# A change to a kernel

A Trainium2 kernel in raw Bass. Each change is traced through the code before it is run; then its result is given, and at the end why.

## The inputs

From the reference program:

~~~python
kernel_name = 'mk_seq_preln_d2_jaxref_r8_5a2305'
~~~

The reference program's inputs, by name, type and shape:

~~~text
L0_attn_x: float32 [8, 256, 128]
L0_attn_Wq: float32 [128, 128]
L0_attn_Wk: float32 [128, 128]
L0_attn_Wv: float32 [128, 128]
L0_attn_Wo: float32 [128, 128]
L0_attn_gate_w: float32 [8]
L0_ffn_W1: float32 [128, 512]
L0_ffn_b1: float32 [512]
L0_ffn_W2: float32 [512, 128]
L0_ffn_b2: float32 [128]
L1_attn_ln_g: float32 [128]
L1_attn_ln_b: float32 [128]
L1_attn_Wq: float32 [128, 128]
L1_attn_bq: float32 [128]
L1_attn_Wk: float32 [128, 128]
L1_attn_bk: float32 [128]
L1_attn_Wv: float32 [128, 128]
L1_attn_bv: float32 [128]
L1_ffn_w_gate: int32 [384, 128]
L1_ffn_w_up: int32 [384, 128]
L1_ffn_w_down: int32 [128, 384]
~~~

## The kernel

This version passes the check below. Parts that the changes do not touch are left out, as marked.

~~~python
from contextlib import ExitStack
import numpy as np
import concourse.bass as bass
from concourse import mybir
ALU = mybir.AluOpType
ACT = mybir.ActivationFunctionType
AX = mybir.AxisListType
F32 = mybir.dt.float32
F16 = mybir.dt.float16
BF16 = mybir.dt.bfloat16
I32 = mybir.dt.int32
U32 = mybir.dt.uint32
P = 128
B, S, D = 8, 256, 128
H, HD = 16, 8
TPB = S // P
INTER = 512
NI = INTER // P
HIDDEN = 384
NG = HIDDEN // P
HC = H // 2
LAM = 0.1
HADAMARD = 0.05
EPS = 1e-5
SCALE = 1.0 / 127.0
# ... lines 26 to 36 stand in the diff
            return ctx.enter_context(nc.sbuf_tensor(name, shape, dt))
        def sem(name):
            return ctx.enter_context(nc.semaphore(name))
        scr = [nc.dram_tensor("scr0", [B, 2, 4, P, S], F16, kind="Internal").ap(),
               nc.dram_tensor("scr1", [B, 2, 2, P, S], F16, kind="Internal").ap()]
        NS = [4, 2]
        xs = sb("xs", [P, B * TPB, D])
        W0 = sb("W0", [P, 6 * D + INTER + NI * D])
        TAB = sb("TAB", [P, 2, 2 * S])
        SM = sb("SM", [P, 4 * D + NI + 5])
        W1 = sb("W1", [P, 3 * D])
        WI = sb("WI", [P, 3 * HIDDEN], I32)
        IDF = sb("IDF", [P, P])
        MSF = sb("MSF", [P, 3, P])
        MSK = sb("MSK", [P, 3, P], BF16)
        WGU = sb("WGU", [P, 2 * HIDDEN], F16)
        WD = sb("WD", [P, NG, D])
        wq, wrq, wk, wrk, wv, wo = [W0[:, n * D:(n + 1) * D] for n in range(6)]
        wi1 = W0[:, 6 * D:6 * D + INTER]
        wi2 = W0[:, 6 * D + INTER:].rearrange("p (n d) -> p n d", n=NI)
        gate_row, b2_row, bv_row = [SM[:, n * D:(n + 1) * D] for n in range(3)]
        b1_col = SM[:, 4 * D:4 * D + NI]
        g_col, b_col, bq_col, bk_col, bqs_col = [SM[:, 4 * D + NI + n:4 * D + NI + n + 1] for n in range(5)]
        EPSC = sb("EPSC", [P, 3, TPB])
        NMN = sb("NMN", [P, 4, 2, TPB])
        NRS = sb("NRS", [P, 4, 2, TPB])
        ZO = sb("ZO", [P, 2])
        STAT = sb("STAT", [P, 4, 2, TPB, 6])
        MV = sb("MV", [P, 4, 2, TPB, 2])
        VE = sb("VE", [P, 4, 2, TPB])
        RS = sb("RS", [P, 4, 2, TPB])
        HOLD = sb("HOLD", [P, 1])
        HELD = sb("HELD", [P, H])
        HOLDA = sb("HOLDA", [P, 4, 2])
        XN = [[sb(f"XN{n}{p}", [P, TPB, D]) for p in range(2)] for n in range(4)]
        XT = [[sb(f"XT{n}{p}", [P, S]) for p in range(2)] for n in range(3)]
        XHL = [sb(f"XHL{p}", [P, 2, S], F16) for p in range(2)]
        TQ = [sb(f"TQ{p}", [P, 2, 2 * S]) for p in range(2)]
        QR = [sb(f"QR{p}", [P, 2, 2, S]) for p in range(2)]
# ... lines 76 to 78 left out
        VA = sb("VA", [P, B * TPB, D])
        VP = [sb(f"VP{p}", [P, TPB, H * 32]) for p in range(2)]
        QS = [[sb(f"QS{L}{p}", [P, H, S], F16) for p in range(2)] for L in range(2)]
        KS = [[sb(f"KS{L}{p}", [P, H, S], F16) for p in range(2)] for L in range(2)]
        PB = [sb(f"PB{n}", [P, 2 * S]) for n in range(RING)]
        NM = [sb(f"NM{p}", [P, H, 3]) for p in range(2)]
        NMB = [sb(f"NMB{p}", [P, H]) for p in range(2)]
        MT = [[sb(f"MT{p}{c}", [HC, 2, S], F16) for c in range(2)] for p in range(2)]
        OT = [[sb(f"OT{p}{c}", [P, S]) for c in range(2)] for p in range(2)]
        REC = [sb(f"REC{p}", [P, 16, 2]) for p in range(2)]
        Y = [sb(f"Y{p}", [P, TPB * D]) for p in range(2)]
        ZG = [sb(f"ZG{p}", [P, TPB * D]) for p in range(2)]
        Z = [sb(f"Z{p}", [P, TPB * D]) for p in range(2)]
        ZT = [sb(f"ZT{p}", [P, S]) for p in range(2)]
        HR = [TQ[p][:, :, :].rearrange("q a (b t) -> q (a b) t", t=S) for p in range(2)]
        TH = [sb(f"TH{j}", [P, S]) for j in range(NG)]
        GS = [sb(f"GS{j}", [P, 2 * S]) for j in range(NG)]
        GA = [sb(f"GA{j}", [P, S]) for j in range(2)]
        HG = [QR[p][:, :, :, :].rearrange("q a b t -> q (a b) t")[:, 0:NG] for p in range(2)]
        bank = [ctx.enter_context(nc.psum_tensor(f"bank{n}", [P, 512], F32)) for n in range(8)]
        SB_, TB_, VB_, MISC = bank[0:3], bank[3:5], bank[5], bank[6:8]
        s_x, s_w, s_c, s_w1, s_wi = sem("x_loaded"), sem("w0_loaded"), sem("tables_loaded"), sem("w1_loaded"), sem("wint_loaded")
        s_out = sem("out_stored")
        s_init = [[sem(f"stacks_cleared_{L}{p}") for p in range(2)] for L in range(2)]
        s_vz = sem("v_spread_cleared")
        s_msk = sem("masks_narrowed")
        s_prep = sem("weights_prepared")
# ... lines 106 to 118 left out
        s_va = [sem("v_stored_0"), sem("v_stored_1")]
        s_mul = sem("rope_products")
# ... lines 121 to 129 left out
        s_mx = [sem(f"maxima_{L}") for L in range(2)]
# ... lines 131 to 137 left out
        s_cut = sem("probs_masked")
# ... lines 139 to 149 left out
        s_gu, s_gs, s_ga, s_hg = sem("gate_up_psum"), sem("gate_up"), sem("gate_part"), sem("ffn1_hidden")
        s_zo = sem("zero_and_one")
        s_dn = sem("ffn1_psum")
        s_xo = sem("x_final")
        block = ctx.enter_context(nc.Block())
        def at(per, b, k):
            return b * per + k
        def xt_(b):
            return xs[:, bass.ds(b * TPB, TPB), :]
        def va_(b):
            return VA[:, bass.ds(b * TPB, TPB), :]
        def pairs(eng, body):
            body(0, True, False)
            with eng.Fori(1, B // 2 - 1) as i:
                body(i, False, False)
            body(B // 2 - 1, False, True)
        def phases(eng, phase):
            def body(i, first, last):
                phase(2 * i, 0, True, not first)
# ... lines 169 to 171 left out
        def _(sp):
            sp.dma_start(xs[:, :, :], x.rearrange("b (t p) d -> p (b t) d", p=P)).then_inc(s_x, 16)
            sp.dma_start(W0[:, :], w0).then_inc(s_w, 16)
            sp.dma_start(IDF[:, :], ident).then_inc(s_c, 16)
            sp.dma_start(TAB[:, :, :], tab).then_inc(s_c, 16)
            sp.dma_start(MSF[:, :, :], masks).then_inc(s_c, 16)
            sp.dma_start(SM[:, :], small).then_inc(s_c, 16)
            sp.dma_start(W1[:, :], w1).then_inc(s_w1, 16)
            sp.dma_start(WI[:, :], wint).then_inc(s_wi, 16)
            def load_stack(L, b, p, c):
                R = NS[L] * HD
                h = R // 2
                cs = slice(HC * c, HC * (c + 1))
                sq, sk = [scr[L][bass.ds(b, 1), n].rearrange("o s (d h) t -> (o s d) h t", h=H) for n in range(2)]
                for dst, src in ((QS[L][p][0:R, cs], sq[:, cs]), (QS[L][p][R:R + h, cs], sq[0:h, cs]),
                                 (KS[L][p][0:h, cs], sk[0:h, cs]), (KS[L][p][h:h + R, cs], sk[:, cs])):
# ... lines 188 to 194 stand in the diff
                            sp.wait_ge(s_st[L][c], 64)
                        load_stack(L, b, b, c)
            def store_parts(i, first, last):
                for p in range(2):
                    b = 2 * i + p
                    for n in range(2):
                        sp.wait_ge(s_lo[n], at(1, b, 1))
                        sp.dma_start(scr[0][bass.ds(b, 1), n].rearrange("o s f t -> f (o s) t"),
                                     PR[p][:, n]).then_inc(s_scr[0][p], 16)
                if first:
                    first_stacks(0, (32, 32))
            pairs(sp, store_parts)
            def load_max(L, b, p, c):
                sp.wait_ge(s_ms[L], at(2, b, c + 1))
                for n in range(2):
                    sp.dma_start(QS[L][p][MROW + n:MROW + n + 1, HC * c:HC * (c + 1), :],
                                 MT[p][c][:, n, :]).then_inc(s_mi[L][c], 16)
            def store1(b, p):
                sp.wait_ge(s_lo1, at(1, b, 1))
                for n in range(2):
                    sp.dma_start(scr[1][bass.ds(b, 1), n].rearrange("o s f t -> f (o s) t"),
                                 PR1[p][:, n]).then_inc(s_scr[1][p], 16)
            def store_out(b, p):
                sp.wait_ge(s_xo, at(1, b, 1))
                sp.dma_start(out[bass.ds(b, 1)].rearrange("o (t p) d -> p (o t) d", p=P), xt_(b)).then_inc(s_out, 16)
            for L in range(2):
                def phase(b, p, scores, tail, more=True):
                    load_max(L, b, p, 1)
                    if more:
                        sp.wait_ge(s_t[L], at(16, b, HC))
# ... lines 225 to 227 left out
                    if L == 0 and not (isinstance(b, int) and b < 2):
                        store1(b - 2, p)
                    if L == 1 and isinstance(b, int) and b == 0:
                        store1(B - 1, 1)
                    if L == 1 and not (isinstance(b, int) and b < 2):
                        store_out(b - 2, p)
                    if more:
                        sp.wait_ge(s_t[L], at(16, b, H))
# ... lines 236 to 239 left out
                if L == 1:
                    for q in range(2):
                        sp.wait_ge(s_scr[1][q], 16 * B)
                phase(1, 1, True, True)
                with sp.Fori(1, B // 2 - 1) as i:
# ... lines 245 to 248 left out
                phase(B - 2, 0, True, True, more=False)
                phase(B - 1, 1, False, True, more=False)
                if L == 0:
                    load_max(1, 0, 0, 0)
                if L == 0:
                    store1(B - 2, 0)
                else:
                    for b in range(B - 2, B):
                        store_out(b, b % 2)
            sp.wait_ge(s_out, 16 * B)
        @block.gpsimd
        def _(pool):
# ... lines 261 to 263 left out
            def clear_stack(L, p):
                pool.memset(QS[L][p][:, :, :].bitcast(U32), 0).then_inc(s_init[L][p], 1)
                pool.wait_ge(s_init[L][p], 1)
                pool.memset(KS[L][p][0:MROW].bitcast(U32), 0).then_inc(s_init[L][p], 1)
                pool.wait_ge(s_init[L][p], 2)
                pool.memset(KS[L][p][MROW:P], 1.0).then_inc(s_init[L][p], 1)
                pool.wait_ge(s_init[L][p], 3)
            pool.wait_ge(s_pool, 3)
            pool.memset(KS[0][0][MROW:P], 1.0).then_inc(s_init[0][0], 1)
            pool.wait_ge(s_init[0][0], 3)
            clear_stack(0, 1)
# ... lines 275 to 280 left out
            def rstd(n, b, p):
# ... lines 282 to 284 left out
                pool.tensor_tensor(VE[:, n, p], MV[:, n, p, :, 1], EPSC[:, 0], ALU.add).then_inc(chain, 1)
                if n:
                    pool.tensor_tensor(NMN[:, n, p], MV[:, n, p, :, 0], EPSC[:, 2], ALU.mult).then_inc(chain, 1)
                pool.wait_ge(chain, at(k, b, k // 2))
                pool.tensor_tensor(RS[:, n, p], VE[:, n, p], EPSC[:, 1], ALU.pow).then_inc(chain, 1)
                if n:
                    pool.wait_ge(chain, at(k, b, 3))
                    pool.tensor_tensor(NRS[:, n, p], NMN[:, n, p], RS[:, n, p], ALU.mult).then_inc(chain, 1)
            def rotate(b, p, first):
                if not first:
                    pool.wait_ge(s_lo[1], at(1, b, -1))
                for n in range(2):
                    pool.wait_ge(s_mul, at(2, b, n + 1))
                    pool.tensor_tensor(QR[p][:, n, 0], TQ[p][:, n, 0:S], TQ[p][:, n, S:2 * S],
                                       ALU.add).then_inc(s_rot, 1)
# ... lines 300 to 302 left out
            def stage_a(i, first, last):
                b = 2 * i
                rotate(b, 0, first)
                if not last:
                    rstd(0, b + 2, 0)
                rotate(b + 1, 1, first)
                lo_k(b, 0)
                if not last:
                    rstd(0, b + 3, 1)
                lo_k(b + 1, 1)
# ... lines 313 to 320 stand in the diff
                for e in range(2):
                    ins = pool.tensor_copy(dst[:, :, :, 40 * e:40 * e + 8],
                                           va_(b).rearrange("q t (c f d) -> q t c f d", f=2, d=HD)[:, :, :, e])
                ins.then_inc(s_vp[L], 1)
            def cut(b, p, s):
                pool.wait_ge(s_e[0], at(16, b, s + 1))
                pool.tensor_tensor(HELD[:, s:s + 1], EPSC[:, 0, 0:1], EPSC[:, 0, 0:1], ALU.add)
                pr = PB[s % RING][:, :].rearrange("q (n k) -> q n k", n=2)[:, :, 0:P]
                pool.affine_select(out=pr, in_=pr, compare_op=ALU.is_ge, fill=0.0, base=0, pattern=[[0, 2], [1, P]],
                                   channel_multiplier=-1).then_inc(s_cut, 1)
            def tail_a(c, p, s):
                if s == 2:
                    pool.wait_ge(s_y[0], at(1, c, 1))
                    gb = gate_row.rearrange("q (o d) -> q o d", o=1).to_broadcast([P, TPB, D])
                    yv = Y[p][:, :].rearrange("q (t d) -> q t d", t=TPB)
                    pool.tensor_tensor(ZG[p][:, :].rearrange("q (t d) -> q t d", t=TPB), yv, gb, ALU.mult).then_inc(s_z, 1)
                if s == 9:
                    rstd(1, c, p)
                if s == 12:
                    pool.wait_ge(s_xn[1], at(1, c, 1))
                    b2 = b2_row.rearrange("q (o d) -> q o d", o=1).to_broadcast([P, TPB, D])
                    pool.tensor_tensor(xt_(c), xt_(c), b2, ALU.add).then_inc(s_xb, 1)
# ... lines 343 to 345 left out
            def tail_e(c, p, s):
                if s == 2:
                    pool.wait_ge(s_y[1], at(1, c, 1))
                    pool.tensor_tensor(xt_(c), xt_(c), Y[p][:, :].rearrange("q (t d) -> q t d", t=TPB),
                                       ALU.add).then_inc(s_res[2], 1)
                if s == 3:
                    rstd(3, c, p)
                if s - 1 in GU:
                    j = GU.index(s - 1)
                    pool.wait_ge(s_gs, at(3, c, j + 1))
                    if j or not (isinstance(c, int) and c == 0):
                        pool.wait_ge(s_ga, at(6, c, 2 * j))
                    pool.tensor_tensor(GA[0][:, :], TH[j][:, :], GS[j][:, 0:S], ALU.mult).then_inc(s_ga, 1)
                    pool.wait_ge(s_ga, at(6, c, 2 * j + 1))
                    if j or not (isinstance(c, int) and c == 0):
                        pool.wait_ge(s_hg, at(3, c, j))
                    pool.tensor_tensor(GA[1][:, :], GA[0][:, :], GS[j][:, 0:S], ALU.add).then_inc(s_ga, 1)
            def tails(L, b, p, s):
                if L == 0:
                    if not (isinstance(b, int) and b < 1):
                        tail_a(b - 1, 1 - p, s)
                    if not (isinstance(b, int) and b < 2):
                        tail_b(b - 2, p, s)
                elif isinstance(b, int) and b == 0:
                    tail_b(B - 1, 1, s)
                else:
                    tail_e(b - 1, 1 - p, s)
            for b in range(2):
                spread_v(0, b, b)
            for L in range(2):
                def phase(b, p, scores, later):
# ... lines 377 to 382 stand in the diff
                        tails(L, b, p, s)
                phases(pool, phase)
                for s in range(H):
                    if L == 0 and s == 3:
                        pool.wait_ge(s_pv[0], 4 * B)
                        for b in range(2):
                            spread_v(1, b, b)
                    tails(L, B, 0, s)
        @block.scalar
        def _(act):
# ... lines 393 to 397 left out
            fill(QS[0][0][:, :, :].rearrange("q h t -> q (h t)").bitcast(F32), 0).then_inc(s_init[0][0], 1)
            fill(KS[0][0][0:MROW].rearrange("q h t -> q (h t)").bitcast(F32), 0).then_inc(s_init[0][0], 1)
# ... lines 400 to 404 left out
            def stage_a(i, first, last):
                for p in range(2):
                    b = 2 * i + p
                    for n in range(2):
                        act.wait_ge(s_rot, at(2, b, n + 1))
                        act.activation(QR[p][:, n, 1], QR[p][:, n, 0], ACT.Square,
                                       scale=float(np.sqrt(LAM / QSCALE)) if n == 0 else 1.0).then_inc(s_act, 1)
                    act.wait_ge(s_v[0], at(1, b, 1))
                    act.copy(va_(b), bank[4 + 3 * p][:, 0:S].rearrange("q (t d) -> q t d", t=TPB)).then_inc(s_va[0], 1)
                    if not first:
# ... lines 415 to 424 left out
            def exp(L, b, p, s):
                act.wait_ge(s_t[L], at(16, b, s + 1))
                if not (isinstance(b, int) and 4 * b + s // 4 - 1 <= 0):
# ... lines 428 to 430 left out
            def hi_max(L, b, p, c):
                act.wait_ge(s_mt[L], at(2, b, c + 1))
                act.copy(MT[p][c][:, 0], MISC[1][0:HC, 0:S]).then_inc(s_mh[L], 1)
            def normalise(n, b, p):
                act.wait_ge(s_rstd[n], at(4, b, 4))
                act.copy(HOLDA[:, n, p:p + 1], ZO[:, 0:1])
                for t in range(TPB):
                    ins = act.activation(XN[n][p][:, t], xs[:, b * TPB + t], ACT.Identity, bias=NRS[:, n, p, t:t + 1],
                                         scale=RS[:, n, p, t:t + 1])
                ins.then_inc(s_xn[n], 1)
            def evac_o(L, b, p, c):
                act.wait_ge(s_pv[L], at(4, b, 2 * c + 2))
                act.copy(OT[p][c][:, :], VB_[:, 0:S]).then_inc(s_o[L], 1)
            def tail_a(c, p, s):
                if s == 5:
                    act.wait_ge(s_zp, at(1, c, 1))
                    act.copy(ZT[p][:, :], MISC[1][:, 0:S]).then_inc(s_zt, 1)
                if s == 11:
                    normalise(1, c, p)
                if s == 13:
                    act.wait_ge(s_xtp[1], at(1, c, 1))
                    act.copy(XT[1][p][:, :], MISC[1][:, 0:S]).then_inc(s_xt[1], 1)
            def tail_b(c, p, s):
                if s in (3, 4):
                    k = s - 3
                    act.wait_ge(s_h, at(2, c, k + 1))
                    for j in range(2):
                        ins = act.activation(HR[p][:, 2 * k + j], MISC[1 - k][:, j * S:(j + 1) * S], ACT.Relu,
                                             bias=b1_col[:, 2 * k + j:2 * k + j + 1])
                    ins.then_inc(s_hr, 1)
                if s == 10:
                    normalise(2, c, p)
                if s == 12:
                    act.wait_ge(s_xtp[2], at(1, c, 1))
                    act.activation(XT[2][p][:, :], MISC[0][:, 0:S], ACT.Identity, bias=b_col,
                                   scale=g_col).then_inc(s_xt[2], 1)
                if s == 14:
                    act.wait_ge(s_qk1, at(1, c, 1))
                    act.activation(QR1[p][:, 0], MISC[0][:, 0:S], ACT.Identity, bias=bqs_col, scale=QSCALE)
                    act.activation(QR1[p][:, 1], MISC[0][:, S:2 * S], ACT.Identity, bias=bk_col).then_inc(s_qr1, 1)
                    act.wait_ge(s_qr1, at(1, c, 1))
                    if not (isinstance(c, int) and c < 2):
                        act.wait_ge(s_scr[1][p], at(16, c, -16 * p))
                    act.copy(PR1[p][:, :, 0], QR1[p][:, :, :]).then_inc(s_hi1, 1)
# ... lines 475 to 481 stand in the diff
                    j = GU.index(s)
                    act.wait_ge(s_gu, at(3, c, j + 1))
                    act.activation(TH[j][:, :], MISC[j % 2][:, 0:S], ACT.Tanh, scale=0.5 * SCALE)
                    act.mul(GS[j][:, :], MISC[j % 2][:, :], SCALE * float(np.sqrt(0.5))).then_inc(s_gs, 1)
            def tails(L, b, p, s):
                if L == 0:
                    if not (isinstance(b, int) and b < 1):
                        tail_a(b - 1, 1 - p, s)
                    if not (isinstance(b, int) and b < 2):
                        tail_b(b - 2, p, s)
                elif isinstance(b, int) and b == 0:
                    tail_b(B - 1, 1, s)
                else:
                    tail_e(b - 1, 1 - p, s)
            act.wait_ge(s_prep, 2)
            hi_max(0, 0, 0, 0)
            for L in range(2):
                if L == 1:
                    act.wait_ge(s_pv[0], 4 * B)
# ... lines 501 to 514 stand in the diff
                for s in range(H):
                    if L == 0 and s == M0[0]:
                        hi_max(1, 0, 0, 0)
                    tails(L, B, 0, s)
        @block.vector
        def _(dve):
            for k in range(2):
# ... lines 522 to 525 left out
            def variance(n, b, p, chain):
# ... lines 527 to 530 left out
                for t in range(TPB):
                    ins = dve.bn_aggr(MV[:, n, p, t], STAT[:, n, p, t])
                ins.then_inc(s_var[n], 1)
            def normalise(n, b, p):
                dve.wait_ge(s_rstd[n], at(2, b, 2))
                for t in range(TPB):
                    ins = dve.tensor_scalar(XN[n][p][:, t], xs[:, b * TPB + t], MV[:, n, p, t, 0:1], RS[:, n, p, t:t + 1],
                                            ALU.subtract, ALU.mult)
                ins.then_inc(s_xn[n], 1)
            def products(b, p):
                for n in range(2):
                    dve.wait_ge(s_qk, at(2, b, n + 1))
                    dve.tensor_tensor(TQ[p][:, n], bank[2 + n + 3 * p][:, :], TAB[:, n], ALU.mult).then_inc(s_mul, 1)
# ... lines 544 to 549 stand in the diff
                if not last:
                    variance(0, b + 2, 0, s_stat[0])
                products(b + 1, 1)
                if not last:
                    normalise(0, b + 2, 0)
                    variance(0, b + 3, 1, s_stat[0])
                lo_q(b, 0)
# ... lines 557 to 581 stand in the diff
                    cs = slice(s + 1 - HC, s + 1)
                    dve.tensor_tensor(NMB[p][:, cs], NM[p][:, cs, 1], NM[p][:, cs, 2], ALU.min).then_inc(s_mb, 1)
            def lo_max(L, b, p, c):
                dve.wait_ge(s_mh[L], at(2, b, c + 1))
                dve.tensor_tensor(MT[p][c][:, 1], MISC[1][0:HC, 0:S], MT[p][c][:, 0], ALU.subtract).then_inc(s_ms[L], 1)
            def norm_o(L, c, p):
                o = MISC[0][:, :].rearrange("q (n r) -> q n r", r=32)
                dve.wait_ge(s_ot[L], at(1, c, 1))
                dve.reciprocal(REC[p][:, :, :], o[:, :, 16:18]).then_inc(s_rec[L], 1)
                dve.wait_ge(s_rec[L], at(1, c, 1))
                dve.tensor_tensor(Y[p][:, :].rearrange("q (n e d) -> q n e d", e=2, d=HD),
                                  o[:, :, 0:16].rearrange("q n (e d) -> q n e d", e=2),
                                  REC[p][:, :, :].rearrange("q n (e o) -> q n e o", o=1).to_broadcast([P, 16, 2, HD]),
                                  ALU.mult).then_inc(s_y[L], 1)
            def add_stream(c, other, done):
# ... lines 597 to 603 stand in the diff
                if s == 4:
                    dve.wait_ge(s_z, at(2, c, 1))
# ... lines 606 to 612 stand in the diff
            def tail_b(c, p, s):
                if s == 7:
                    dve.wait_ge(s_f, at(1, c, 1))
                    dve.wait_ge(s_xb, at(1, c, 1))
                    add_stream(c, m0, s_res[1])
                    variance(2, c, p, s_stat[2])
                if s == 15:
# ... lines 620 to 622 left out
                    bv = bv_row.rearrange("q (o d) -> q o d", o=1).to_broadcast([P, TPB, D])
                    dve.tensor_tensor(va_(c), MISC[1][:, 0:S].rearrange("q (t d) -> q t d", t=TPB), bv,
                                      ALU.add).then_inc(s_va[1], 1)
            def tail_e(c, p, s):
                if s == 2:
                    norm_o(1, c, p)
                if s == 3:
# ... lines 630 to 645 stand in the diff
                        tail_a(b - 1, 1 - p, s)
                    if not (isinstance(b, int) and b < 2):
                        tail_b(b - 2, p, s)
# ... lines 649 to 656 stand in the diff
                if s == M0[0] + 1:
                    lo_max(0, 0, 0, 0)
            for L in range(2):
                def phase(b, p, scores, later):
                    for s in range(H):
                        if scores:
                            maximum(L, b + 1, 1 - p, s)
                        if s == M1[L] + 1:
                            lo_max(L, b, p, 1)
                        if scores and s == M0[L] + 1:
                            lo_max(L, b + 1, 1 - p, 0)
                        tails(L, b, p, s)
                phases(dve, phase)
                for s in range(H):
                    if L == 0:
                        maximum(1, 0, 0, s)
# ... lines 673 to 679 stand in the diff
                pe.wait_ge(s_xn[n], at(1, b, 1))
                for t in range(TPB):
                    ins = pe.transpose(dst[:, t * P:(t + 1) * P], XN[n][p][:, t], IDF[:, :])
                ins.then_inc(s_xtp[n], 1)
            def project(b, p, first):
                xt = XT[0][p]
                pe.wait_ge(s_xt[0], at(1, b, 1))
                if not first:
                    pe.wait_ge(s_mul, at(2, b, -2))
                    pe.wait_ge(s_va[0], at(1, b, -1))
# ... lines 690 to 692 left out
                for t in range(TPB):
                    ins = pe.matmul(bank[4 + 3 * p][:, t * D:(t + 1) * D], xt[:, t * P:(t + 1) * P], wv,
                                    start=True, stop=True)
                ins.then_inc(s_v[0], 1)
            def stage_a(i, first, last):
                for p in range(2):
                    project(2 * i + p, p, first)
                for p in range(2):
                    if not last:
                        norm_t(0, 2 * i + 2 + p, p, bank[p])
            pe.wait_ge(s_w, 16)
            pe.wait_ge(s_c, 64)
# ... lines 705 to 719 stand in the diff
                    pe.matmul(o[:, 2 * P:3 * P], MSK[:, 0], MSK[:, 1], start=True, stop=True, skip_group_check=True)
                    ins = pe.matmul(o[:, P:3 * P], q[:, P:2 * P], k[:, :], start=False, stop=True,
                                    skip_group_check=True)
                else:
                    pe.matmul(o[:, 0:S], q[:, 0:P], k[:, :], start=True, stop=True)
                    ins = pe.matmul(o[:, S:2 * S], q[:, P:2 * P], k[:, :], start=True, stop=True)
                ins.then_inc(s_s[L], 1)
            def max_rows(L, b, p, c):
                if L == 0:
                    pe.wait_ge(s_mb, at(2, b, c + 1))
                else:
                    pe.wait_ge(s_mx[L], at(16, b, HC * (c + 1)))
                if c == 1 or not (isinstance(b, int) and b == 0):
                    pe.wait_ge(s_ms[L], at(2, b, c))
                cs = slice(HC * c, HC * (c + 1))
                m = MISC[1]
                pe.transpose(m[0:HC, 0:P], NM[p][:, cs, 0], IDF[:, :])
                pe.transpose(m[0:HC, P:2 * P], NMB[p][:, cs] if L == 0 else NM[p][:, cs, 1],
                             IDF[:, :]).then_inc(s_mt[L], 1)
            def shifted(L, b, p, s):
                if s % HC == 0:
                    pe.wait_ge(s_mi[L][s // HC], at(32, b, 32))
                if s >= 2 or not (isinstance(b, int) and b == 0):
                    pe.wait_ge(s_e[L], at(16, b, s - 1))
                q, k, o = QS[L][p][:, s], KS[L][p][:, s], TB_[s % 2]
                pe.matmul(o[:, 0:S], k[:, 0:P], q[:, :], start=True, stop=True)
                if L == 0:
                    ins = pe.matmul(o[:, S:S + P], k[:, P:2 * P], q[:, P:2 * P], start=True, stop=True)
                else:
                    ins = pe.matmul(o[:, S:2 * S], k[:, P:2 * P], q[:, :], start=True, stop=True)
                ins.then_inc(s_t[L], 1)
            def pv(L, b, p, g):
                pe.wait_ge(s_cut if L == 0 else s_e[1], at(16, b, 4 * g + 4))
                if g == 0:
                    pe.wait_ge(s_vp[L], at(1, b, 1))
                if g % 2 == 0 and not (isinstance(b, int) and 2 * b + g // 2 == 0):
                    pe.wait_ge(s_o[L], at(2, b, g // 2))
                for kt in range(TPB):
                    for j in range(4):
                        s = 4 * g + j
                        v = VP[p][:, kt, 32 * (8 * (g // 2) + 2 * j + g % 2):][:, 0:32]
                        pr = PB[s % RING]
                        if L == 0 and kt == 1:
                            o, pr = VB_[32 * j:32 * j + 32, P:S], pr[:, S:S + P]
                        else:
                            o, pr = VB_[32 * j:32 * j + 32, 0:S], pr[:, kt * S:(kt + 1) * S]
                        ins = pe.matmul(o, v, pr, start=(g % 2 == 0 and kt == 0), stop=True, skip_group_check=True)
                ins.then_inc(s_pv[L], 1)
# ... lines 768 to 774 stand in the diff
                                           OT[p][k][:, t * P:(t + 1) * P], IDF[:, :])
                ins.then_inc(s_ot[L], 1)
            def tail_a(c, p, s, free1, free2):
                if s == 2:
                    turn_o(0, c, p)
                if s == 5:
                    pe.wait_ge(s_z, at(2, c, 2))
                    pe.wait_ge(*free1)
                    for t in range(TPB):
                        ins = pe.transpose(MISC[1][:, t * P:(t + 1) * P], Z[p][:, t * D:(t + 1) * D], IDF[:, :])
                    ins.then_inc(s_zp, 1)
                if s == 7:
                    pe.wait_ge(s_zt, at(1, c, 1))
                    for t in range(TPB):
                        ins = pe.matmul(MISC[1][:, t * D:(t + 1) * D], ZT[p][:, t * P:(t + 1) * P], wo,
                                        start=True, stop=True)
                    ins.then_inc(s_wo, 1)
                if s == 13:
                    pe.wait_ge(s_var[1], at(1, c, 1))
                    if free2 is not None:
                        pe.wait_ge(*free2)
                    norm_t(1, c, p, MISC[1])
            def tail_b(c, p, s, free1, free0, free2):
                if s in (3, 4):
                    k = s - 3
                    if k == 0:
                        pe.wait_ge(s_xt[1], at(1, c, 1))
                        pe.wait_ge(*free1)
                    else:
                        pe.wait_ge(*free0)
                    for j in range(2):
                        n = 2 * k + j
                        ins = pe.matmul(MISC[1 - k][:, j * S:(j + 1) * S], wi1[:, n * P:(n + 1) * P], XT[1][p][:, :],
                                        start=True, stop=True)
                    ins.then_inc(s_h, 1)
                if s == 6:
                    pe.wait_ge(s_hr, at(2, c, 2))
                    for t in range(TPB):
                        for n in range(NI):
                            ins = pe.matmul(MISC[0][:, t * D:(t + 1) * D], HR[p][:, n, t * P:(t + 1) * P], wi2[:, n],
                                            start=(n == 0), stop=(n == NI - 1))
                    ins.then_inc(s_f, 1)
                if s == 12:
                    pe.wait_ge(s_var[2], at(1, c, 1))
                    norm_t(2, c, p, MISC[0])
                if s == 14:
                    pe.wait_ge(s_xt[2], at(1, c, 1))
                    for n in range(2):
                        ins = pe.matmul(MISC[0][:, n * S:(n + 1) * S], W1[:, n * D:(n + 1) * D], XT[2][p][:, :],
                                        start=True, stop=True)
                    ins.then_inc(s_qk1, 1)
                if s == 15:
                    pe.wait_ge(*free2)
                    for t in range(TPB):
                        ins = pe.matmul(MISC[1][:, t * D:(t + 1) * D], XT[2][p][:, t * P:(t + 1) * P], W1[:, 2 * D:3 * D],
                                        start=True, stop=True)
                    ins.then_inc(s_v[1], 1)
# ... lines 832 to 839 stand in the diff
                    j = GU.index(s)
                    if j == 0:
                        pe.wait_ge(s_y[1], at(1, c, 1))
                        pe.wait_ge(s_xlo, at(1, c, 1))
                    if j == 1 and free2 is not None:
                        pe.wait_ge(*free2)
                    if j == 2:
                        pe.wait_ge(s_gs, at(3, c, 1))
                    for n in range(2):
                        w = WGU[:, n * HIDDEN + j * P:n * HIDDEN + (j + 1) * P]
                        for k in range(2):
# ... lines 851 to 861 stand in the diff
                own = not (isinstance(b, int) and b == B)
                has_b = not (isinstance(b, int) and b < 2)
                m1 = (s_ms[L], at(2, b, 2)) if own else None
                m0 = ((s_ms[L], at(2, b, 3)) if own else (s_ms[1], 1)) if with_scores or (L == 0 and not own) else None
                if L == 0:
                    if has_b:
                        tail_b(b - 2, p, s, m1 or (s_va[1], B - 2), (s_y[0], at(1, b, 0)), (s_xt[1], at(1, b, 0)))
                    if not (isinstance(b, int) and b < 1):
                        tail_a(b - 1, 1 - p, s, (s_hr, at(2, b, -3)) if has_b else m1, m0)
                elif isinstance(b, int) and b == 0:
# ... lines 872 to 883 stand in the diff
                    for s in range(H):
                        if with_scores:
                            scores(L, b + 1, 1 - p, s)
                        shifted(L, b, p, s)
                        if s == 1 and later:
                            pv(L, b - 1, 1 - p, 3)
                        if s == M1[L]:
                            if L == 1 and isinstance(b, int) and b == 1:
                                pe.wait_ge(s_va[1], B)
                            elif L == 1 and later:
                                pe.wait_ge(s_gs, at(3, b, -3))
                            elif L == 0 and with_scores:
                                pe.wait_ge(s_mx[0], at(16, b, H + 1))
# ... lines 897 to 904 stand in the diff
                            max_rows(L, b + 1, 1 - p, 0)
                        tails(L, b, p, s, with_scores)
                phases(pe, phase)
                if L == 0:
                    pe.wait_ge(s_mx[0], 16 * B)
                    pe.wait_ge(s_prep, 4)
                for s in range(H):
                    if L == 0:
                        scores(1, 0, 0, s)
                    if s == 1:
                        pv(L, B - 1, 1, 3)
                    if L == 0 and s == M0[0]:
                        pe.wait_ge(s_res[0], B)
# ... lines 918 to 924 stand in the diff
                    pe.wait_ge(s_va[1], B - 1)
def _program_inputs(inputs):
    a = {k: np.asarray(v) for k, v in inputs.items()}
    heads = np.array([head_of_slot(s) for s in range(H)])
    feat = (np.arange(HD)[:, None] + HD * heads[None, :]).reshape(-1)
    rot = ((np.arange(HD)[:, None] + HD // 2) % HD + HD * heads[None, :]).reshape(-1)
# ... lines 931 to 933 left out
    j = np.arange(P) // H
    cos = np.cos(ang).astype(np.float32).T[j % half]
    sin = np.sin(ang).astype(np.float32).T[j % half] * np.where(j < half, -1, 1).astype(np.float32)[:, None]
    qs = np.float32(QSCALE)
    tab = np.stack([np.concatenate([cos * qs, sin * qs], 1), np.concatenate([cos, sin], 1)], 1)
    c = np.ascontiguousarray
    w0 = np.concatenate([a["L0_attn_Wq"][feat].T, a["L0_attn_Wq"][rot].T, a["L0_attn_Wk"][feat].T,
                         a["L0_attn_Wk"][rot].T, a["L0_attn_Wv"].T, a["L0_attn_Wo"].T, a["L0_ffn_W1"],
                         a["L0_ffn_W2"].reshape(NI, P, D).transpose(1, 0, 2).reshape(P, NI * D)], 1)
    def rows(v):
        return np.broadcast_to(v[None, :], (P, D))
    def col(v):
        return v.reshape(-1, P).T
    small = np.concatenate([rows(np.tile(a["L0_attn_gate_w"], H)), rows(a["L0_ffn_b2"]), rows(a["L1_attn_bv"]),
# ... lines 948 to 950 left out
    wint = np.concatenate([a["L1_ffn_w_gate"].T, a["L1_ffn_w_up"].T,
                           a["L1_ffn_w_down"].T.reshape(NG, P, D).transpose(1, 0, 2).reshape(P, NG * D)], 1)
# ... lines 953 to 956 left out
def kernel(**inputs):
# ... lines 958 to 963 left out
    out = nc.dram_tensor("out_x", (B, S, D), F32, kind="ExternalOutput").ap()
# ... lines 965 to 967 left out
~~~

## The check

Each version is built for the chip and then run in the instruction-level simulator with its race detector on. The run must end, and the outputs must be finite and agree with the reference within bounds. A version can fail by a data race, a semaphore race, a deadlock, NaN or inf, wrong values, a read of memory that it has not written, or a refusal by the build. The simulator fills memory that was never written with NaN and refuses most reads of bytes that still belong to an earlier tile.

## Change 1, to the kernel above

~~~diff
--- before.py
+++ after.py
@@ -26,11 +26,19 @@
 QSCALE = 1.0 / float(np.sqrt(HD))
 MROW = 96
 RING = 8
-GU = (9, 12, 13)
+GU = (11, 12, 13)
 M0 = (10, 10)
 M1 = (1, 0)
+PV = ((5, 10, 14), (5, 9, 13))
 def head_of_slot(s):
     return 2 * (4 * (s // 8) + s % 4) + (s % 8) // 4
+def score_bank(s):
+    return 1 if s % H == H - 1 else s % H % 3
+def bank_free(s):
+    t = s - 1
+    while score_bank(t) != score_bank(s):
+        t -= 1
+    return t + 1
 def program(nc, x, w0, tab, small, w1, wint, ident, masks, out):
     with ExitStack() as ctx:
         def sb(name, shape, dt=F32):
@@ -188,7 +196,7 @@
                     sp.dma_start(dst, src).then_inc(s_st[L][c], 16)
             def first_stacks(L, stored):
                 for b in range(2):
-                    sp.wait_ge(s_init[L][b], 3)
+                    sp.wait_ge(s_init[L][b], 6 if L else 3)
                     sp.wait_ge(s_scr[L][b], stored[b])
                     for c in range(2):
                         if b == 1:
@@ -313,8 +321,14 @@
             for p in range(2):
                 rstd(0, p, p)
             pairs(pool, stage_a)
-            clear_stack(1, 0)
-            clear_stack(1, 1)
+            def clear_part(p, n):
+                cs = slice(HC * (n % 2), HC * (n % 2 + 1))
+                if n < 4:
+                    part = QS[1][p][:, cs] if n < 2 else KS[1][p][0:MROW, cs]
+                    pool.memset(part.bitcast(U32), 0).then_inc(s_init[1][p], 1)
+                else:
+                    pool.memset(KS[1][p][MROW:P, cs], 1.0).then_inc(s_init[1][p], 1)
+                pool.wait_ge(s_init[1][p], n + 1)
             def spread_v(L, b, p):
                 pool.wait_ge(s_va[L], at(1, b, 1))
                 dst = VP[p][:, :, :].rearrange("q t (c r) -> q t c r", r=64)
@@ -377,6 +391,9 @@
                     for s in range(H):
                         if L == 0:
                             cut(b, p, s)
+                            if isinstance(b, int) and b < 2 and s % 2 == 0 and 2 <= s <= 12:
+                                pool.wait_ge(s_cut, at(16, b, s + 1))
+                                clear_part(b, s // 2 - 1)
                         if later and scores and s == 6:
                             pool.wait_ge(s_pv[L], at(4, b, 0))
                             spread_v(L, b + 1, 1 - p)
@@ -475,7 +492,7 @@
             def tail_e(c, p, s):
                 if s == 6:
                     normalise(3, c, p)
-                if s == 8:
+                if s == 9:
                     act.wait_ge(s_xtp[3], at(1, c, 1))
                     act.copy(XHL[p][:, 0], MISC[1][:, 0:S]).then_inc(s_xt[3], 1)
                 if s in GU:
@@ -501,14 +518,14 @@
                 def phase(b, p, scores, later):
                     for s in range(H):
                         exp(L, b, p, s)
+                        if s == 1 and later:
+                            evac_o(L, b - 1, 1 - p, 1)
                         if s == M1[L]:
                             hi_max(L, b, p, 1)
-                        if s == 1 and later:
-                            evac_o(L, b - 1, 1 - p, 1)
-                        if s == 10:
-                            evac_o(L, b, p, 0)
                         if s == M0[L] and scores:
                             hi_max(L, b + 1, 1 - p, 0)
+                        if s == 11:
+                            evac_o(L, b, p, 0)
                         tails(L, b, p, s)
                 phases(act, phase)
                 evac_o(L, B - 1, 1, 1)
@@ -544,6 +561,15 @@
             def lo_q(b, p):
                 dve.wait_ge(s_hi, at(2, b, 1))
                 dve.tensor_tensor(PR[p][:, 0, 2:4], QR[p][:, 0], PR[p][:, 0, 0:2], ALU.subtract).then_inc(s_lo[0], 1)
+            def prepare():
+                dve.tensor_copy(MSK[:, :, :], MSF[:, :, :]).then_inc(s_msk, 1)
+                dve.wait_ge(s_wi, 16)
+                dve.tensor_copy(WGU[:, :], WI[:, 0:2 * HIDDEN]).then_inc(s_prep, 1)
+                dve.tensor_scalar(bqs_col, bq_col, QSCALE, None, ALU.mult).then_inc(s_prep, 1)
+                dve.tensor_scalar(WD[:, :, :], WI[:, 2 * HIDDEN:].rearrange("p (n d) -> p n d", n=NG), SCALE, None,
+                                  ALU.mult).then_inc(s_prep, 1)
+                dve.tensor_scalar(gate_row, gate_row, HADAMARD, None, ALU.mult).then_inc(s_prep, 1)
+                dve.wait_ge(s_prep, 4)
             def stage_a(i, first, last):
                 b = 2 * i
                 products(b, 0)
@@ -557,25 +583,19 @@
                 if not last:
                     normalise(0, b + 3, 1)
                 lo_q(b + 1, 1)
+                if first:
+                    prepare()
             for p in range(2):
                 variance(0, p, p, s_stat[0])
             for p in range(2):
                 normalise(0, p, p)
             dve.wait_ge(s_c, 64)
             pairs(dve, stage_a)
-            dve.tensor_copy(MSK[:, :, :], MSF[:, :, :]).then_inc(s_msk, 1)
-            dve.wait_ge(s_wi, 16)
-            dve.tensor_copy(WGU[:, :], WI[:, 0:2 * HIDDEN]).then_inc(s_prep, 1)
-            dve.tensor_scalar(bqs_col, bq_col, QSCALE, None, ALU.mult).then_inc(s_prep, 1)
-            dve.tensor_scalar(WD[:, :, :], WI[:, 2 * HIDDEN:].rearrange("p (n d) -> p n d", n=NG), SCALE, None,
-                              ALU.mult).then_inc(s_prep, 1)
-            dve.tensor_scalar(gate_row, gate_row, HADAMARD, None, ALU.mult).then_inc(s_prep, 1)
-            dve.wait_ge(s_prep, 4)
             def maximum(L, b, p, s):
                 n = 3 if L == 0 else 2
                 dve.wait_ge(s_s[L], at(16, b, s + 1))
                 w = 384 if L == 0 else 512
-                dve.tensor_reduce(NM[p][:, s, 0:n], SB_[s % 3][:, 0:w].rearrange("q (n k) -> q n k", n=n),
+                dve.tensor_reduce(NM[p][:, s, 0:n], SB_[score_bank(s)][:, 0:w].rearrange("q (n k) -> q n k", n=n),
                                   AX.X, ALU.max, negate=True).then_inc(s_mx[L], 1)
                 if L == 0 and s % HC == HC - 1:
                     dve.wait_ge(s_mx[L], at(16, b, s + 1))
@@ -597,7 +617,7 @@
                 dve.tensor_tensor(xt_(c), xt_(c), other, ALU.add).then_inc(done, 1)
                 dve.wait_ge(done, at(1, c, 1))
                 held()
-            m0 = MISC[0][:, 0:S].rearrange("q (t d) -> q t d", t=TPB)
+            m0, m1 = [m[:, 0:S].rearrange("q (t d) -> q t d", t=TPB) for m in MISC]
             def tail_a(c, p, s):
                 if s == 2:
                     norm_o(0, c, p)
@@ -606,7 +626,6 @@
                     dve.scalar_tensor_tensor(out=Z[p][:, :], in0=ZG[p][:, :], scalar=1.0, in1=Y[p][:, :],
                                              op0=ALU.add, op1=ALU.mult).then_inc(s_z, 1)
                 if s == 8:
-                    m1 = MISC[1][:, 0:S].rearrange("q (t d) -> q t d", t=TPB)
                     dve.wait_ge(s_wo, at(1, c, 1))
                     add_stream(c, m1, s_res[0])
                     variance(1, c, p, s_stat[1])
@@ -630,16 +649,20 @@
                     dve.wait_ge(s_res[2], at(1, c, 1))
                     held()
                     variance(3, c, p, s_stat[3])
-                if s == 8:
+                if s == 9:
                     dve.wait_ge(s_xt[3], at(1, c, 1))
                     dve.tensor_tensor(XHL[p][:, 1], MISC[1][:, 0:S], XHL[p][:, 0], ALU.subtract).then_inc(s_xlo, 1)
-                if s - 2 in GU:
-                    j = GU.index(s - 2)
-                    dve.wait_ge(s_ga, at(6, c, 2 * j + 2))
-                    dve.tensor_tensor(HG[p][:, j], GA[1][:, :], GS[j][:, S:2 * S], ALU.mult).then_inc(s_hg, 1)
-            def tail_f(c):
-                dve.wait_ge(s_dn, at(1, c, 1))
-                dve.tensor_tensor(xt_(c), xt_(c), m0, ALU.add).then_inc(s_xo, 1)
+                if s in (13, 15):
+                    hidden(c, p, s // 2 - 6)
+            def hidden(c, p, j):
+                dve.wait_ge(s_ga, at(6, c, 2 * j + 2))
+                dve.tensor_tensor(HG[p][:, j], GA[1][:, :], GS[j][:, S:2 * S], ALU.mult).then_inc(s_hg, 1)
+            def tail_f(c, p, s):
+                if s == 0:
+                    hidden(c, p, 2)
+                if s == 3:
+                    dve.wait_ge(s_dn, at(1, c, 1))
+                    dve.tensor_tensor(xt_(c), xt_(c), m1, ALU.add).then_inc(s_xo, 1)
             def tails(L, b, p, s):
                 if L == 0:
                     if not (isinstance(b, int) and b < 1):
@@ -649,8 +672,8 @@
                 elif isinstance(b, int) and b == 0:
                     tail_b(B - 1, 1, s)
                 else:
-                    if s == 0 and not (isinstance(b, int) and b < 2):
-                        tail_f(b - 2)
+                    if not (isinstance(b, int) and b < 2):
+                        tail_f(b - 2, p, s)
                     tail_e(b - 1, 1 - p, s)
             for s in range(H):
                 maximum(0, 0, 0, s)
@@ -673,7 +696,8 @@
                         if s == M0[0] + 1:
                             lo_max(1, 0, 0, 0)
                     tails(L, B, 0, s)
-            tail_f(B - 1)
+            for s in (0, 3):
+                tail_f(B - 1, 1, s)
         @block.tensor
         def _(pe):
             def norm_t(n, b, p, dst):
@@ -705,15 +729,15 @@
             for p in range(2):
                 norm_t(0, p, p, bank[p])
             pairs(pe, stage_a)
-            pe.wait_ge(s_mul, 2 * B)
-            pe.wait_ge(s_va[0], B)
+            pe.wait_ge(s_mul, 2 * B - 2)
+            pe.wait_ge(s_va[0], B - 1)
             pe.wait_ge(s_msk, 1)
             def scores(L, b, p, s):
                 if s % HC == 0:
                     pe.wait_ge(s_st[L][s // HC], at(64, b, 64))
-                if s >= 3 or not (isinstance(b, int) and b == 0):
-                    pe.wait_ge(s_mx[L], at(16, b, s - 2 if s >= 3 else (0, -2, -1)[s]))
-                q, k, o = QS[L][p][0:MROW, s], KS[L][p][0:MROW, s], SB_[s % 3]
+                if bank_free(s) > 0 or not (isinstance(b, int) and b == 0):
+                    pe.wait_ge(s_mx[L], at(16, b, bank_free(s)))
+                q, k, o = QS[L][p][0:MROW, s], KS[L][p][0:MROW, s], SB_[score_bank(s)]
                 if L == 0:
                     pe.matmul(o[:, 0:P], MSK[:, 0], MSK[:, 1], start=True, stop=True)
                     pe.matmul(o[:, 0:P], q[:, 0:P], k[:, 0:P], start=False, stop=True, skip_group_check=True)
@@ -768,7 +792,7 @@
             def turn_o(L, c, p):
                 pe.wait_ge(s_o[L], at(2, c, 2))
                 if L == 1 and not (isinstance(c, int) and c == 0):
-                    pe.wait_ge(s_xo, at(1, c, 0))
+                    pe.wait_ge(s_gs, at(3, c, 0))
                 for t in range(TPB):
                     for k in range(2):
                         ins = pe.transpose(MISC[0][:, (2 * t + k) * P:(2 * t + k + 1) * P],
@@ -832,8 +856,10 @@
             def tail_e(c, p, s, free1, free2):
                 if s == 2:
                     turn_o(1, c, p)
-                if s == 8:
-                    if free1 is not None:
+                if s == 9:
+                    if not (isinstance(c, int) and c == 0):
+                        pe.wait_ge(s_xo, at(1, c, 0))
+                    else:
                         pe.wait_ge(*free1)
                     norm_t(3, c, p, MISC[1])
                 if s in GU:
@@ -851,11 +877,13 @@
                             ins = pe.matmul(MISC[j % 2][:, n * S:(n + 1) * S], w, XHL[p][:, k], start=(k == 0),
                                             stop=(k == 1))
                     ins.then_inc(s_gu, 1)
-            def tail_f(c, p):
+            def tail_f(c, p, free1):
+                if free1 is not None:
+                    pe.wait_ge(*free1)
                 pe.wait_ge(s_hg, at(3, c, 3))
                 for t in range(TPB):
                     for n in range(NG):
-                        ins = pe.matmul(MISC[0][:, t * D:(t + 1) * D], HG[p][:, n, t * P:(t + 1) * P], WD[:, n],
+                        ins = pe.matmul(MISC[1][:, t * D:(t + 1) * D], HG[p][:, n, t * P:(t + 1) * P], WD[:, n],
                                         start=(n == 0), stop=(n == NG - 1))
                 ins.then_inc(s_dn, 1)
             def tails(L, b, p, s, with_scores):
@@ -872,12 +900,14 @@
                     tail_b(B - 1, 1, s, m1, (s_qr1, B - 1), (s_ms[1], 3))
                 else:
                     tail_e(b - 1, 1 - p, s, m1, m0)
-                    if s == 0 and has_b:
-                        tail_f(b - 2, p)
+                    if s == 3 and has_b:
+                        tail_f(b - 2, p, m1)
             pe.wait_ge(s_w1, 16)
             for s in range(H):
                 scores(0, 0, 0, s)
                 if s == M0[0]:
+                    pe.wait_ge(s_mul, 2 * B)
+                    pe.wait_ge(s_va[0], B)
                     max_rows(0, 0, 0, 0)
             for L in range(2):
                 def phase(b, p, with_scores, later):
@@ -897,8 +927,8 @@
                             elif L == 0:
                                 pe.wait_ge(s_va[1], at(1, b, -2))
                             max_rows(L, b, p, 1)
-                        if s in (5, 9, 13):
-                            pv(L, b, p, s // 4 - 1)
+                        if s in PV[L]:
+                            pv(L, b, p, PV[L].index(s))
                         if with_scores and s == M0[L]:
                             if later:
                                 pe.wait_ge(s_res[0] if L == 0 else s_xlo, at(1, b, 0))
@@ -918,7 +948,7 @@
                         max_rows(1, 0, 0, 0)
                     tails(L, B, 0, s, False)
                 if L == 1:
-                    tail_f(B - 1, 1)
+                    tail_f(B - 1, 1, None)
                 if L == 0:
                     pe.wait_ge(s_e[0], 16 * B)
                     pe.wait_ge(s_o[0], 2 * B)
~~~

### Trace

1. Hunks in order.
 - Top: `GU` (9,12,13)→(11,12,13); new `PV`, `score_bank`, `bank_free`.
 - SP: `first_stacks` waits `s_init[1][b]` for 6.
 - Pool: `clear_stack(1, …)` removed; `clear_part` runs in layer 0, phases 0 and 1.
 - Act: XHL copy slot 8→9; second-half evacuation before `hi_max`; first-half evacuation 10→11.
 - DVE: `prepare()` moved into the first stage-A body; `score_bank` in `maximum`; `m1` hoisted; XHL low part at 9; `hidden` at 13, 15 and next slot 0; `tail_f` reads MISC[1] at slot 3.
 - PE: weaker `s_mul`/`s_va` waits, then full ones at slot 10; new score bank waits; `turn_o` waits `s_gs`; `norm_t(3)` at 9 waits `s_xo`; `tail_f` writes MISC[1] at slot 3; `pv` slots from `PV`.

2. Score banks. Slots 0..14 give s%3, and slot 15 gives 1. `bank_free`: slot 0 finds t=-4 (slot 12, bank 0), value -3; slot 1 finds t=-1 (slot 15), value 0; slot 2 finds t=-2 (slot 14), value -1; slot 3 gives 1; slot 14 gives 12; slot 15 finds 13, value 14. Each wait covers the last reader of that bank, since DVE increments `s_mx` in slot order. For b=0, slots 0 to 2 skip the wait. In layer 1 this is preceded by `pe.wait_ge(s_mx[0], 16 * B)`. DVE reads the bank named by the same function.

3. Did the old slot-0 wait (all 16 previous maxima) protect something else? Layer 1 `max_rows(b, 1)` at slot 0 waits `s_mx[1]` at 16(b+1) itself, and layer 0 waits `s_mb`. The layer 0 MISC[1] reuse at slot 1 keeps `s_mx[0] >= 16b+17`, which follows DVE's slot 15 read of the earlier phase. This closes.

4. End of stage A. `s_mul >= 14` and `s_va >= 7` cover block 6: banks 2, 3, 4. Block 7 holds banks 5, 6, 7. Norm banks 0 and 1 were read before `s_xt[0]`, which `project` waited for. Scores 0..9 touch only banks 0 to 2. `max_rows` at slot 10 writes bank 7, after `s_mul >= 16` and `s_va >= 8`. Shifted products (banks 3, 4) and `pv` (bank 5) come later still.

5. `prepare()`. It runs in body(0), outside the Fori, after `dve.wait_ge(s_c, 64)` and with its own wait for `s_wi`. Both loads are issued unconditionally at SP's start, so it cannot hang. It increments `s_prep` four times and `s_msk` once, as before. Pool reads `gate_row` after `s_y[0]`, a DVE increment much later.

6. Clearing. b=0 and 1 are ints in the first `phases` body; s=2,4,…,12 gives n=0..5, six increments per p. n=0,1 clear QS halves, n=2,3 clear KS rows 0:96, n=4,5 set rows 96:128 to one. Coverage equals the old one. An fp16 half of 8×256 per partition is a whole number of words for U32. Could SP overtake it? `first_stacks` waits 6. Could SP hang there? Its layer 1 call is in left-out lines, but it needs `s_scr[1]`, produced from `tail_b` in phases 2 and later, after the clears; pool does not wait on those loads within phases 0 and 1 in printed code.

7. `PV[0]=(5,10,14)` against the ring of 8. The exp guard implies `s_pv >= 4b + s//4 - 1` (the wait itself is left out). exp(8) needs group 0 from PE slot 5; exp(12) needs group 1 from slot 10; next phase's exp(0) needs group 2 from slot 14. PE slot 14 first runs `shifted(14)`, waiting for exp(12), which needs only group 1, already issued. Group 1 needs cut(7); group 2 needs cut(11). No cycle.

8. VB evacuation. Group 2 waits `s_o >= 2b+1`, given by Act slot 11 after `s_pv >= 4b+2`. PE reaches group 2 at 14 (layer 0) or 13 (layer 1). Act slot 10 `hi_max` needs PE's slot 10 `max_rows`, which precedes both. At slot 1 Act now takes `s_pv >= 4b` first, then `s_mt`; PE issues group 3 before `max_rows`, so the orders agree.

9. MISC[1] in layer 1, phase b, c=b-1. Slot 0: `max_rows` waits `s_gs >= 3b-3`, the last gate reader. Slot 3: `tail_f(b-2)` waits `s_ms >= 2b+2`, from DVE slot 1, then `s_hg >= 3(b-2)+3`. DVE reads at slot 3 and increments `s_xo` to b-1. Slot 9: `norm_t(3)` waits `s_xo >= c = b-1`, equal. Slot 10: `max_rows(b+1, 0)` waits `s_xlo >= b`, from DVE slot 9. Slot 12: gate j=1 waits `s_ms >= 2b+3`. For b=1, slot 9 uses `s_ms >= 4` instead. Each reader is covered.

10. The tail at b=B has `m1=None`. `tail_f(6)` at slot 3 follows `turn_o`'s `s_gs >= 21`, covering the gate j=1 read of block 6. Final `tail_f(7, 1, None)` waits `s_hg >= 24`, which follows all gate reads. DVE finishes with s=0 and 3, giving `hidden(7,1,2)` before `s_dn >= 8`.

11. MISC[0]. `turn_o(1,c)` waits `s_gs >= 3c`, covering gate outputs 0 and 2 of c-1; `tail_f` no longer uses this bank. Gate j=0 waits `s_y[1] >= c+1`, so `norm_o` has read. For c=0, `shifted` at slot 1 waits for exp(15) of phase 0, after Act's slot 14 read of MISC[0]. Closed.

12. TH, GS, GA and HG. Act overwrites GS[j] for c after `s_gu`; PE issued that after slot 3's `s_hg >= 3c`, so `hidden(c-1, 2)` and Pool's reads are complete. Pool at 12, 13, 14 needs `s_hg` 3c, 3c+1, 3c+2, produced at DVE slots 0, 13, 15. Does Pool 14 waiting for DVE 15 make a cycle? DVE 15 needs scores(15) and `s_ga >= 6c+4` from Pool 13; neither depends on Pool 14, as layer 1 has no cut. Next slot 0 takes `s_ga >= 6c+6`. Indices s//2-6 are 0 and 1. HG parity: `tail_f(b-2, p)` matches on DVE and PE.

13. Slot 9 chain: Act's `normalise(3)` at 6 precedes PE's transpose at 9, Act's copy at 9, then DVE at 9; gates at 11 wait `s_xlo`. SP's `store_out(b-2)` waits `s_xo >= b-1`, from slot 3 of phase b, after only a wait for HC shifted products, which need nothing from that store. `m1` is defined before `tail_a` and `tail_f`, with MISC a list of two banks.

14. Weighing. No fault was found. The riskiest new access is PE's `tail_f` write to MISC[1] between the row maxima and `norm_t(3)`; it is closed by `s_ms >= 2b+2` before it and `pe.wait_ge(s_xo, at(1, c, 0))` after it. The residual risk is in left-out lines, chiefly where SP calls `first_stacks(1, …)`. The forecast is a pass.

Verdict before the run: it passes the check (chance of passing: 88 in 100).

### Result

The version passed the check.

## Why change 1 passed

A near version failed with a data race:

~~~text
RaceCondition: Serialization hazard (Pool instruction with Q7 core 6 writing SBUF partitions 96-111 then Pool instruction with Q7 core 0 writing SBUF partitions 96-111): the earlier instruction is Pool instruction #87 and engine Pool is only synchronized with Pool instructions through #70 when the current instruction issues; two Q7 cores both reading, or both writing, the same 16 SBUF partitions at the same time can corrupt data and hang the Pool engine (seen on trn2 hardware). Make the Pool engine wait for the earlier instruction's completion before it issues the current one.
Earlier instruction:
[cut]
~~~

From that version to this one:

~~~diff
--- before.py
+++ after.py
@@ -329,4 +329,5 @@
                 else:
                     pool.memset(KS[1][p][MROW:P, cs], 1.0).then_inc(s_init[1][p], 1)
+                pool.wait_ge(s_init[1][p], n + 1)
             def spread_v(L, b, p):
                 pool.wait_ge(s_va[L], at(1, b, 1))
@@ -392,4 +393,5 @@
                             cut(b, p, s)
                             if isinstance(b, int) and b < 2 and s % 2 == 0 and 2 <= s <= 12:
+                                pool.wait_ge(s_cut, at(16, b, s + 1))
                                 clear_part(b, s // 2 - 1)
                         if later and scores and s == 6:
~~~

The place most easily broken is Pool's fill `pool.memset(KS[1][p][MROW:P, cs], 1.0)`, which now runs between start-0 Pool work. Its operand starts at partition 96, so its core 0 takes partitions 96-111. In `cut`, the operands start at 0, so core 6 takes the same 16.

The deciding rule comes from the message: two Q7 cores may not both read or both write the same 16 partitions at once, so Pool must wait for completion. The Trainium skill's GPSIMD reference adds that consecutive Pool instructions are no barrier between cores.

`pool.wait_ge(s_cut, at(16, b, s + 1))` closes the way in. For b=0, s=10 it waits for 11, which is that slot's own `affine_select`. `pool.wait_ge(s_init[1][p], n + 1)` closes the way out, before the next start-0 instruction.

The near version lacked both waits. Its message, core 6 then core 0, is the entry direction. Pool instruction #87 is likely a `cut` instruction just before the fill at s=10, since the KS clear of `0:MROW` uses only cores 0 to 5. The exit direction alone was not run.

The old `clear_stack` waited on `s_init` after each memset.

On a chip. No chip run of this version is shown, and a pass in the simulator leaves that open.

The trace in hindsight. The forecast was right, but no step closed the hazard that the near version met. Step 6 counted the six increments and the rows, `96:128` among them, but never named either added Pool wait or asked which Q7 cores a start at partition 96 gives. Step 14 put the main risk at MISC[1].

Step 13 is false in "after only a wait for HC shifted products": each SP phase first calls `load_max(L, b, p, 1)`, which waits for `s_ms` at 2b+2. That value comes from DVE slot 1, so its conclusion stands.

Step 6 rested on the left-out call of `first_stacks(1, …)`, step 7 on the left-out exp wait, and step 13 on left-out SP lines. The pass settles these doubts for the simulator only.

To carry over. When Pool work on a partition slice that starts above 0 is moved between Pool instructions that start at 0, map the Q7 cores from each operand's start and check for a completion wait on both sides of it.
